# A change to a kernel

A Trainium2 kernel in raw Bass. Each change is traced through the code before it is run; then its result is given, and at the end why.

## The inputs

From the reference program:

~~~python
kernel_name = 'mk_adaln_d1_jaxref_r8_2bd802'
~~~

The reference program's inputs, by name, type and shape:

~~~text
L0_attn_x: float32 [8, 512, 128]
L0_attn_Wqkv: float32 [384, 128]
L0_attn_bqkv: float32 [384]
L0_attn_Wout: float32 [128, 128]
L0_attn_bout: float32 [128]
L0_attn_gamma: float32 [128]
L0_attn_beta: float32 [128]
L0_ffn_ln1_w: float32 [128]
L0_ffn_ln1_b: float32 [128]
L0_ffn_w_qkv: float32 [128, 384]
L0_ffn_w_proj: float32 [128, 128]
L0_ffn_ln2_w: float32 [128]
L0_ffn_ln2_b: float32 [128]
L0_ffn_gate_w: float32 [128, 8]
L0_ffn_gate_b: float32 [8]
L0_ffn_w1: float32 [8, 128, 512]
L0_ffn_w2: float32 [8, 512, 128]
L0_c: float32 [8, 128]
L0_wmod: float32 [128, 768]
~~~

## The kernel

This version passes the check below. Parts that the changes do not touch are left out, as marked.

~~~python
import concourse.bass as bass
from concourse import mybir
from contextlib import ExitStack
import math
F32 = mybir.dt.float32
BF16 = mybir.dt.bfloat16
I32 = mybir.dt.int32
U32 = mybir.dt.uint32
ALU = mybir.AluOpType
ACT = mybir.ActivationFunctionType
AX = mybir.AxisListType.X
P = 128
B = 8
L = 512
D = 128
H = 16
E = D // H
C = L // P
T = B * C
NE = 8
HID = 4 * D
HC = HID // P
MT = T + NE - 1
G = 4
GH = H // G
VW = 32
S = H // 2
KR = 6 * E
HALF = P // 2
# ... lines 30 to 32 left out
HS = D + NE
LAG = 2
Q_PART = (0, 0, 0, 1, 1, 2)
K_PART = (0, 1, 2, 0, 1, 0)
LIN_HALF = [(p // GH) % 2 for p in range(H)]
# ... lines 38 to 48 left out
C_LEFT = C_FIRST + NE
# ... lines 50 to 53 left out
def adaln_kernel(nc, x, wqkv, bqkv, wout, bout, gamma, beta, ln1_w, ln1_b, w_qkv, w_proj,
# ... lines 55 to 62 left out
    with top:
        def sb(name, shape, dt=F32, ctx=top):
            return ctx.enter_context(nc.sbuf_tensor(name, shape, dt))
        k.bank = [top.enter_context(nc.psum_tensor(f"bank{i}", [P, 4 * P], F32)) for i in range(4)]
# ... lines 67 to 71 left out
        k.h_all = sb("h_all", [P, (T + LAG) * HS])
        k.h_tiles = k.h_all[:].rearrange("p (t s) -> p t s", s=HS)
        k.qs = [sb(f"q_stack{i}", [P, S, L], BF16) for i in range(2)]
        k.ks = [sb(f"k_stack{i}", [P, S, L], BF16) for i in range(2)]
# ... lines 76 to 81 left out
        k.w1_all, k.w2_all = arena[:, 0:NE * HID], arena[:, NE * HID:2 * NE * HID]
# ... lines 83 to 86 left out
        k.ident = k.cst[:, C_ID:C_ID + P]
# ... lines 88 to 95 left out
        k.gatew = sb("gatew", [P, NE])
# ... lines 97 to 100 left out
        k.rows = sb("rows", [P, 2 * D])
        k.BV, k.BO = k.rows[:, 0:D], k.rows[:, D:2 * D]
        k.gateb = sb("gateb", [P, NE])
# ... lines 104 to 106 left out
        def tiles(ap, n):
            return ap.rearrange("p (c d) -> p c d", c=n)
# ... lines 109 to 114 left out
        k.tiles, k.rep = tiles, rep
# ... lines 116 to 124 left out
def small_loads(nc, sp, k, sem):
    def row(ap, n):
        return ap.rearrange("(o d) -> o d", o=1).to_broadcast([P, n])
    loads = [
        (k.BO, row(k.bout, D)),
        (k.gatew[:], k.gate_w),
        (k.gateb[:], row(k.gate_b, NE)),
# ... lines 132 to 149 left out
def wait(eng, sem, value):
    if isinstance(value, int) and value <= 0:
        return
    eng.wait_ge(sem, value)
def store_parts(sp, dst, parts, stored):
    sp.dma_start(dst.rearrange("z p l -> p z l"), parts[:]).then_inc(stored, 16)
STACK_LOADS = [(side, half, i) for i in range(3) for side in range(2) for half in range(2)]
N_STACK = len(STACK_LOADS) * 16
def load_stack(eng, k, dram, u, b, side, half, i, loaded):
    n, first = 3 - i, HALF * half + E * (0, 3, 5)[i]
    dst = (k.ks if side else k.qs)[u][first:first + E * n].rearrange("p s l -> p (s l)")
    src = dram[b].rearrange("(z i) (h e s) l -> z h e i s l", z=2, h=2, e=E)[side, half].rearrange(
# ... lines 162 to 177 left out
def attention(nc, k):
    with ExitStack() as ctx, ExitStack() as early:
# ... lines 180 to 183 left out
        qs, ks, vp, ones = k.qs, k.ks, k.vp, k.ones
# ... lines 185 to 213 left out
        d_den, d_on, d_ot = d([C, H]), d([C, D]), d([C, 2 * D])
        gatew, shift = d([NE]), d([P])
        half, cen, sq, gy = d([D]), d([D]), d([D]), d([D])
        nm, ve, rs = d([1]), d([1]), d([1])
        st4, mv4 = d([C, 6]), d([C, 2])
        ve4, nm4, rs4, nb4 = d([C]), d([C]), d([C]), d([C])
        rows_out = k.tiles(k.a_space[:, 5504 - 3 * D * C:], C)
        h = k.h_tiles
        d_nt = k.fq_all[:].rearrange("p (u g q) -> p u g q", u=2, g=G)
        pt = k.places.rearrange("p (r x h f) -> p r x h f", r=2, x=2, h=2)
# ... lines 224 to 269 left out
            return a[:, b * W + c * D:b * W + (c + 1) * D]
        def h_of(b):
            return k.h_tiles[:, b * C:(b + 1) * C, 0:D]
        def row(vector, b):
            return k.rep(k.mod4[:, vector + b * D:vector + (b + 1) * D], C)
        def feature(b, z):
            return k.fq_all[:, b * L:(b + 1) * L] if z == 0 else a_fk[:]
        STEPS = range(-3, B + 1)
        d_s_vp = sem("d_values")
        d_s_m, d_s_mr, d_s_mt, d_s_mc = sem("d_max_scores"), sem("d_maxima"), sem("d_maxima_turned"), sem("d_maxima_copied")
        d_s_row = [sem(f"d_maxima_rows{i}") for i in range(2)]
        d_s_s, d_s_e, d_s_pv, d_s_ne = sem("d_scores"), sem("d_probs"), sem("d_values_summed"), sem("d_numerators_out")
        d_s_ft, d_s_fr, d_s_fo = sem("d_turned"), sem("d_reciprocals"), sem("d_normalised")
        d_s_fb, d_s_fe, d_s_fp, d_s_fh = sem("d_turned_back"), sem("d_output_copied"), sem("d_projected"), sem("d_y_ready")
        d_s_gw, d_s_gp, d_s_gb = sem("d_gate_weights"), sem("d_gate_shift_product"), sem("d_gate_bias")
        d_s_pl, d_s_xn, d_s_xy = sem("d_pool_step"), sem("d_last_normed"), sem("d_rows_ready")
        d_s_st, d_s_mv, d_s_ve = sem("d_end_stats"), sem("d_end_means"), sem("d_end_variances")
        d_s_nm, d_s_rt, d_s_nb = sem("d_end_means_turned"), sem("d_end_rstd"), sem("d_end_shift")
# ... lines 288 to 305 stand in the diff
        def weights_in(eng, z):
            with nc.allow_non_contiguous_dma("columns of biases"):
                for half in range(2):
                    rows_of = k.wqkv[z * D:(z + 1) * D, :].rearrange("(s h e) d -> h e s d", h=2, e=E)
                    bias_of = k.bqkv[z * D:(z + 1) * D].rearrange("(s h e o) -> h e s o", h=2, e=E, o=1)
                    eng.dma_start(wl_raw[64 * half:64 * half + 64, z, :], rows_of[half]).then_inc(w_s_l, 16)
                    eng.dma_start(k.bq2[64 * half:64 * half + 64, z:z + 1], bias_of[half]).then_inc(w_s_l, 16)
        with nc.Block() as block:
            @block.sync
            def _(sp):
                def rows(n):
                    sp.wait_ge(d_s_mc, n + 1)
                    u, g = (n // G) % 2, n % G
                    for half in range(2):
                        r = HALF * half + KR
                        sp.dma_start(qs[u][r:r + 1, 2 * g:2 * g + 2, :], mt[8 * half:8 * half + 8, n % 2, :]
                                     ).then_inc(d_s_row[n % 2], 16)
                def store(f):
                    sp.wait_ge(d_s_xy, f + 1)
                    if f >= END:
                        sp.wait_ge(d_s_xl, f - END + 1)
                    else:
                        sp.wait_ge(d_s_xn, f + 1)
                    sp.dma_start(k.rows_dram[f * P:(f + 1) * P, :], rows_out[:, f % C]).then_inc(k.s_rs[f % C], 16)
# ... lines 330 to 342 left out
                def x_in(first, n, loaded):
                    sp.dma_start(k.tiles(k.x_all[:], T)[:, first * C:(first + n) * C, :],
# ... lines 345 to 363 left out
                for s in STEPS:
                    a, b = s + 1, s - 3
                    if has(a):
# ... lines 367 to 375 left out
                        if a == 0:
# ... lines 377 to 379 left out
                            for u in range(2):
                                for half in range(2):
                                    r = HALF * half + KR
                                    sp.dma_start(ks[u][r:r + 1, :, :], ones[:]).then_inc(w_s_o, 16)
# ... lines 384 to 390 left out
                    if s == B:
                        rows(0)
                    if has(b):
                        softmax_parts_out(b)
                for n in range(NB):
                    b, g = n // G, n % G
                    if n + 1 < NB:
                        rows(n + 1)
# ... lines 399 to 402 left out
                    if G < n < 2 * G - 1:
                        for e in range(NE // 2):
                            weights((n - G - 1) * NE // 2 + e)
# ... lines 406 to 409 left out
                    if n >= G + LAG:
                        store(n - G - LAG)
                for f in range(END - LAG, T):
# ... lines 413 to 416 left out
            def _(pool):
# ... lines 418 to 436 left out
                def x_shifted(b):
                    x = k.tiles(of(k.x_all, b), C)
                    pool.tensor_tensor(x, x, row(k.B_OF, b), ALU.add).then_inc(c_s_z, 1)
                def x_ready(b):
                    x, t = of(k.x_all, b), k.tiles(c_t[:], C)
# ... lines 442 to 445 left out
                    pool.tensor_tensor(x, x, c_t[:], ALU.add).then_inc(c_s_x, 1)
                def h_ready(b):
                    t = k.tiles(c_t[:], C)
# ... lines 449 to 451 left out
                    pool.tensor_tensor(h_of(b), t, row(k.SB_OF, b), ALU.add).then_inc(c_s_h, 1)
# ... lines 453 to 484 left out
                def total(src):
                    w = D // 2
                    while w:
                        done(pool.tensor_tensor(half[:, 0:w], src[:, 0:w], src[:, w:2 * w], ALU.add))
                        after()
                        src, w = half, w // 2
                def row_rest(f):
                    row, gb = rows_out[:, f % C], k.gb_all[:, f // C * D:(f // C + 1) * D]
# ... lines 493 to 495 left out
                    pool.tensor_tensor(row[:, 2 * D:3 * D], k.x_all[:, f * D:(f + 1) * D], gy[:], ALU.add
                                       ).then_inc(d_s_xy, 1)
                def rows_of(f):
                    y = h[:, f, 0:D]
                    pool.wait_ge(d_s_fh, f + 1)
                    wait(pool, d_s_xn, f)
                    wait(pool, d_s_xy, f)
                    total(y)
                    done(pool.tensor_scalar(nm[:], half[:, 0:1], -1.0 / D, None, ALU.mult))
                    after()
                    done(pool.tensor_scalar(cen[:], y, nm[:], None, ALU.add))
# ... lines 507 to 510 left out
                    done(pool.tensor_scalar(ve[:], half[:, 0:1], 1.0 / D, LN_EPS, ALU.mult, ALU.add))
# ... lines 512 to 514 left out
                    wait(pool, d_s_fb, f - C + LAG + 1 if f >= C else 0)
                    wait(pool, k.s_rs[f % C], 16 * (f // C))
                    pool.tensor_scalar(rows_out[:, f % C, 0:D], cen[:], rs[:], None, ALU.mult).then_inc(d_s_xn, 1)
# ... lines 518 to 555 left out
                done(pool.tensor_scalar(gatew[:], k.gatew[:], k.lnw[:, 2:3], None, ALU.mult))
# ... lines 557 to 567 left out
                for n in range(G, NB):
# ... lines 569 to 572 left out
                rows_of(END - 1)
                pool.wait_ge(d_s_ve, 1)
                pool.tensor_scalar(nm4[:], mv4[:, :, 0], -1.0, None, ALU.mult).then_inc(d_s_nm, 1)
# ... lines 576 to 579 left out
                for f in range(END, T):
# ... lines 581 to 584 left out
            def _(pe):
                def products(g):
# ... lines 587 to 591 left out
                    for j in range(GH):
                        for gg in range(2):
                            p = GH * (2 * hp + gg) + j
                            rows = slice(HALF * LIN_HALF[p], HALF * LIN_HALF[p] + KR)
                            last = pe.matmul(b_at[gg][:, j * P:(j + 1) * P],
                                             ks[u][rows, LIN_SLOT[p], c * P:(c + 1) * P],
                                             qs[u][rows, LIN_SLOT[p], c * P:(c + 1) * P], start=True, stop=True)
# ... lines 599 to 624 left out
                def turn(q):
                    pe.wait_ge(s_nt, q + 1)
                    wait(pe, s_on, q)
                    for g in range(G):
                        last = pe.transpose(b_tr[:, g * P:(g + 1) * P], nt[:, q % 2, g * P:(g + 1) * P], k.ident)
                    last.then_inc(s_tr, 1)
                def turn_back(q):
                    pe.wait_ge(s_on, q + 1)
                    wait(pe, s_yc, q)
                    pe.transpose(b_oy[:, 0:P], on[:, q % 2, :], k.ident).then_inc(s_ot, 1)
# ... lines 635 to 646 left out
                def a_turn(a):
                    pe.wait_ge(a_s_xn, a + 1)
                    wait(pe, c_s_r1, 2 * (a - 5) + 1)
                    for c in range(C):
                        last = pe.transpose(b_x[:, c * P:(c + 1) * P], a_xn[:, c * D:(c + 1) * D], k.ident)
# ... lines 652 to 672 left out
                def a_key_turn(a):
                    pe.wait_ge(a_s_ph, 2 * a + 2)
                    for c in range(C):
                        last = pe.transpose(b_y[:, c * P:(c + 1) * P], a_fk[:, c * P:(c + 1) * P], k.ident)
                    last.then_inc(a_s_kt, 1)
                def c_turn(b):
# ... lines 679 to 682 left out
                    for c in range(C):
                        last = pe.transpose(b_x[:, c * P:(c + 1) * P], c_xn[:, c * D:(c + 1) * D], k.ident)
# ... lines 685 to 702 left out
                def max_scores(m, x, bank):
                    b, g = m // G, m % G
                    if g == 0 and x == 0:
                        pe.wait_ge(k.s_stk[b % 2], (B // 2 + b // 2 + 1) * N_STACK)
                    qt, half, slot = x // 4, x % 2, 2 * g + x // 2 % 2
                    rows = half_rows(half, 0)
                    pe.matmul(bank[:], qs[b % 2][rows, slot, qt * P:(qt + 1) * P], ks[b % 2][rows, slot, :],
                              start=True, stop=True).then_inc(d_s_m, 1)
                def turn_maxima(m, bank):
                    pe.wait_ge(d_s_mr, m * 16 + 16)
                    pe.transpose(bank[0:4 * C, 0:P], mx[:, m % 2, :], k.ident).then_inc(d_s_mt, 1)
                def scores(n, kt, i):
                    u, g, x, half = (n // G) % 2, n % G, i // 2, 1 - i % 2
                    if n == 0 and kt == 0:
                        if i == 0:
                            pe.wait_ge(c_s_ht, LATE[0] + 1)
                        elif i == 1:
                            pe.wait_ge(c_s_vc, LATE[0])
                        elif i == 2:
                            pe.wait_ge(c_s_r1, 2 * LATE[0])
# ... lines 723 to 731 stand in the diff
                    pe.wait_ge(d_s_e, n * 16 + 4 * kt + 4)
                    if kt == 0:
                        wait(pe, d_s_ne, n)
                        if g == 0:
                            pe.wait_ge(d_s_vp, (b + 1) * C)
                    for q in range(GH):
                        last = pe.matmul(b_num[VW * q:VW * q + E + 1, :], vp[b % 2][:, kt, GH * g + q, :],
                                         pt[:, kt % 2, q % 2, q // 2, :],
                                         start=(kt == 0), stop=(kt == C - 1), tile_position=(0, VW * q),
                                         skip_group_check=True)
                    last.then_inc(d_s_pv, 1)
                def d_turn(f, bank):
                    u, c = (f // G) % 2, f % G
                    pe.wait_ge(d_s_ne, f // G * G + G)
                    for g in range(G):
                        last = pe.transpose(bank[:, g * P:(g + 1) * P], d_nt[:, u, g, c * P:(c + 1) * P], k.ident)
                    last.then_inc(d_s_ft, 1)
                def d_turn_back(f, bank):
                    pe.wait_ge(d_s_fo, f + 1)
                    last = pe.transpose(bank[:, 0:P], d_on[:, f % C, :], k.ident)
                    if gated(f):
                        pe.wait_ge(d_s_xn, f - LAG + 1)
                        last = pe.transpose(bank[:, P:2 * P], rows_out[:, (f - LAG) % C, 0:D], k.ident)
                    last.then_inc(d_s_fb, 1)
                def d_project(f, bank):
                    pe.wait_ge(d_s_fe, f + 1)
                    last = pe.matmul(bank[:, 0:P], d_ot[:, f % C, 0:D], k.wproj[:], start=True, stop=True)
                    if gated(f):
                        last = pe.matmul(bank[:, P:P + NE], d_ot[:, f % C, D:2 * D], gatew[:], start=True, stop=True)
                    last.then_inc(d_s_fp, 1)
                def gate_shift(bank):
                    pe.wait_ge(d_s_gw, 1)
                    pe.matmul(bank[:, 0:NE], shift[:], k.gatew[:], start=True, stop=True).then_inc(d_s_gp, 1)
                def early_maximum(m):
                    if m == 0:
                        pe.wait_ge(s_am, 2 * B * NL)
                    elif m == 18:
                        pe.wait_ge(s_on, B * C)
                    elif m == 19:
                        pe.wait_ge(s_yc, B * C)
                    wait(pe, d_s_mr, m - 1 if m < 18 else m - 3 if m > 19 else 0)
                    max_scores(m // 16, m % 16, early_bank(m))
                def late_turn(b, bank):
                    pe.wait_ge(c_s_n[2], b + 1)
                    for c in range(C):
                        last = pe.transpose(bank[:, c * P:(c + 1) * P], c_xn[:, c * D:(c + 1) * D], k.ident)
# ... lines 778 to 788 left out
                def bank_of_late_piece(n, kt):
                    if n == 0 and kt == 0:
                        pe.wait_ge(d_s_mr, 2 * 16)
                    elif n == 0:
                        pe.wait_ge(c_s_p1, 2 * LATE[0] + kt - 1)
                    elif n == 1 and kt == 0:
                        pe.wait_ge(c_s_vc, LATE[0] + 1)
                    elif n == 1 and kt == 2:
                        pe.wait_ge(d_s_gb, 1)
                    elif n == 2 and kt == 2:
                        pe.wait_ge(c_s_ht, LATE[1] + 1)
                    elif n == 2 and kt == 3:
                        pe.wait_ge(c_s_p1, 2 * LATE[1] + 1)
                    elif n == 3 and kt == 0:
                        pe.wait_ge(c_s_p1, 2 * LATE[1] + 2)
                    elif n == 3 and kt == 2:
                        pe.wait_ge(c_s_vc, LATE[1] + 1)
                def maximum(n, kt, j):
                    m = (n + 2) * 16 + 4 * kt + j
                    if j < 3:
                        pe.wait_ge(d_s_mr, m - 2)
                    elif n < G and kt != 1:
                        bank_of_late_piece(n, kt)
                    elif kt == 1:
                        pe.wait_ge(d_s_mc, n + 2)
                    elif kt == 2 and n >= G:
                        pe.wait_ge(d_s_fo, n - G + 1)
                    elif kt == 3 and n >= G:
                        pe.wait_ge(d_s_fe, n - G + 1)
                    elif kt == 0 and n > G:
                        pe.wait_ge(d_s_fh, n - G)
# ... lines 820 to 832 stand in the diff
                    elif n:
# ... lines 834 to 840 stand in the diff
                        turn_maxima(n + 1, bank)
                    elif n == 0 and kt == 1:
                        late_query(LATE[0], bank)
                    elif n == 0 and kt == 2:
                        late_key(LATE[0], bank)
                    elif n == 0 and kt == 3:
                        late_value(LATE[0], bank)
                    elif n == 1 and kt == 1:
                        gate_shift(bank)
                    elif n == 2 and kt == 1:
                        late_turn(LATE[1], bank)
                    elif n == 2 and kt == 2:
                        late_query(LATE[1], bank)
                    elif n == 2 and kt == 3:
                        late_key(LATE[1], bank)
# ... lines 856 to 863 stand in the diff
                pe.wait_ge(w_s_v, SILU)
                pe.wait_ge(w_s_k, 32)
                pe.transpose(k.bank[1][:, 0:B], c_silu, k.ident[0:B, 0:B]).then_inc(w_s_t, 1)
                pe.wait_ge(w_s_l, 16 * 8)
                for z in range(2):
                    pe.transpose(k.bank[0][:, z * P:(z + 1) * P], wl_raw[:, z, :], k.ident).then_inc(w_s_t, 1)
                pe.wait_ge(w_s_v, CT)
                for j in range(2):
                    last = pe.matmul(k.bank[2][:, j * B:(j + 1) * B], wm[:, j * D:(j + 1) * D], ct,
                                     start=True, stop=True)
                last.then_inc(w_s_m, 1)
                for s in STEPS:
                    for d in range(NL):
                        g = s * NL + d
                        if s == -2 and d == 2:
                            pe.wait_ge(w_s_b, 16 * 5)
                            pe.transpose(k.bank[4][:, 0:P], wl_raw[:, 2, :], k.ident).then_inc(w_s_t, 1)
                        if s == -2 and d == 5:
                            pe.matmul(k.bank[3][0:B, :], ct, wm[:, 2 * D:NM * D], start=True, stop=True
                                      ).then_inc(w_s_m, 1)
                        if s == -1 and d == 5:
                            pe.wait_ge(w_s_v, WO)
                            pe.transpose(k.bank[0][:, 3 * P:4 * P], wo_pos, k.ident).then_inc(w_s_t, 1)
# ... lines 887 to 922 left out
                        if unit(g + 1):
                            products(g + 1)
                        if unit(g):
                            numerators(g)
                        if s == B:
                            for m in range(4 * d, 4 * d + 4):
                                early_maximum(m)
                            if d == 4:
                                pe.wait_ge(s_nt, B * C)
                                turn_maxima(0, b_num)
                for n in range(NB):
                    for kt in range(C):
                        step(n, kt)
                values(NB - 1, C - 1)
                for f in range(NB - G, NB):
                    wait(pe, d_s_fh, NB - G)
                    d_turn(f, ring[f % C])
                for f in range(NB - G, NB):
# ... lines 941 to 954 stand in the diff
                def masked(g):
                    dve.wait_ge(s_at, g + 1)
                    wait(dve, s_nm, g - 1)
                    for gg in range(2):
                        dve.tensor_tensor(b_am[:, g % 2, gg], k.tiles(b_at[gg][:], GH), k.rep(k.causal, GH),
                                          ALU.mult).then_inc(s_am, 1)
                def state_masked(b):
                    dve.wait_ge(s_sm, b + 1)
                    w = H * (E + 1)
                    for c in range(C - 1):
                        last = dve.tensor_tensor(spad[b % 2][:, c, :].rearrange("p (h w) -> p h w", h=H)[:, :, 0:E + 1],
                                                 b_z[:, c * w:(c + 1) * w].rearrange("p (h w) -> p h w", h=H),
                                                 k.hmask.unsqueeze(2).to_broadcast([P, H, E + 1]), ALU.mult)
                    last.then_inc(s_sp, 1)
                def normalise(q):
                    dve.wait_ge(s_tr, q + 1)
                    heads = b_tr[:].rearrange("p (h w) -> p h w", h=H)
                    dve.reciprocal(den[:, q % 2, :], heads[:, :, E]).then_inc(s_rc, 1)
# ... lines 973 to 976 left out
                def output(q):
# ... lines 978 to 980 left out
                    dve.tensor_tensor(tile(k.v_all, q // C, q % C), b_oy[:, 0:P], k.BO, ALU.add).then_inc(s_yc, 1)
                def stats(src, b, st, mv, ve, s_st, s_mv, s_ve, s_nb):
                    for c in range(C):
                        dve.bn_stats(st[:, c, :], tile(src, b, c)).then_inc(s_st, 1)
# ... lines 985 to 987 left out
                    for c in range(C):
                        dve.bn_aggr(mv[:, c, :], st[:, c, :]).then_inc(s_mv, 1)
                    dve.wait_ge(s_mv, C * (b + 1))
                    dve.tensor_scalar(ve, mv[:, :, 1], LN_EPS, None, ALU.add).then_inc(s_ve, 1)
# ... lines 992 to 997 left out
                def silu():
                    dve.wait_ge(w_s_e, 1)
                    done(dve.tensor_scalar(c_exp, c_exp, 1.0, None, ALU.add))
# ... lines 1001 to 1008 left out
                def positions(dst, src, half):
                    done(dve.tensor_copy(
                        dst.rearrange("p (a h f) -> p a h f", a=2, h=2)[:, :, half, :].rearrange("p a (j e) -> p a j e", e=E),
                        src.rearrange("p (a j h e) -> p a j h e", a=2, h=2, e=E)[:, :, :, half, :]))
                def projection_weights():
# ... lines 1014 to 1017 left out
                    done(dve.tensor_scalar(k.ca1t[:], k.bank[2][:, B:2 * B], 1.0, None, ALU.add))
                    assert step[0] == QUERY
                    dve.wait_ge(w_s_l, 16 * 8)
                    done(dve.tensor_scalar(k.bq2[:, 2:4], k.bq2[:, 0:2], FEAT_EPS, None, ALU.add))
                    dve.wait_ge(w_s_k, 32)
                    done(dve.reduce_sum(k.den_row[:], k.ident[:, E::VW], AX))
# ... lines 1024 to 1028 left out
                    for half in range(2):
                        positions(k.BV, bv_raw, half)
# ... lines 1031 to 1033 left out
                def modulations():
# ... lines 1035 to 1040 left out
                    for half in range(2):
                        positions(wo_pos, wo_raw, half)
                    after()
                    done(dve.tensor_scalar(sgn, sgn, -1.0, None, ALU.add))
# ... lines 1045 to 1054 left out
                    for z in range(2):
                        for half in range(2):
                            done(dve.tensor_copy(
                                k.wsm[:, z * D + 64 * half:z * D + 64 * half + 64].rearrange("p (e s) -> p s e", e=E),
                                ws_raw[:, z * D:(z + 1) * D].rearrange("p (s h e) -> p s h e", h=2, e=E)[:, :, half, :]))
                    for half in range(2):
                        done(dve.tensor_copy(
                            k.wsm[:, 2 * D:3 * D].rearrange("p (g h j e) -> p g h j e", g=G, h=2, e=E)[:, :, half],
                            ws_raw[:, 2 * D:3 * D].rearrange("p (g j h e) -> p g j h e", g=G, h=2, e=E)[:, :, :, half, :]))
# ... lines 1064 to 1071 left out
                def c_stats(b, m):
                    if m == 0:
                        dve.wait_ge(s_yc, C * (b + 1))
                    elif m == 1:
# ... lines 1076 to 1080 left out
                def a_relu(a, z):
                    dve.wait_ge(a_s_ex, 2 * a + z + 1)
                    dve.tensor_scalar(feature(a, z), (b_x, b_y)[z][:], k.bq2[:, 2 + z:3 + z], FEAT_EPS,
                                      ALU.add, ALU.max).then_inc(a_s_rl, 1)
                def a_feature(a, z):
                    dve.wait_ge(a_s_rl, 2 * a + z + 1)
                    dve.scalar_tensor_tensor(feature(a, z), a_ex[:, z, :], 1.0, feature(a, z), ALU.min, ALU.add
# ... lines 1088 to 1092 left out
                def a_values(a):
                    dve.wait_ge(a_s_v, a + 1)
                    dve.tensor_tensor(k.tiles(of(k.v_all, a), C), k.tiles(b_z[:], C), k.rep(k.BV, C), ALU.add
# ... lines 1096 to 1101 left out
                def maximum(m, x, bank):
                    qt, jj, half = x // 4, x // 2 % 2, x % 2
                    col = half * 8 + jj * 4 + qt
                    dve.wait_ge(d_s_m, m * 16 + x + 1)
                    dve.reduce_max(mx[:, m % 2, col:col + 1], bank[:], AX).then_inc(d_s_mr, 1)
# ... lines 1107 to 1113 left out
                def add(f, bank):
                    dve.wait_ge(d_s_fp, f + 1)
                    y = h[:, f, 0:HS if gated(f) else D]
                    dve.tensor_tensor(y, y, bank[:, 0:HS if gated(f) else D], ALU.add).then_inc(d_s_fh, 1)
# ... lines 1118 to 1120 left out
                def gate_bias(bank):
                    dve.wait_ge(d_s_gp, 1)
                    dve.tensor_tensor(h[:, LAG:T + LAG, D:HS], k.rep(bank[:, 0:NE], T), k.rep(k.gateb[:], T), ALU.add
# ... lines 1124 to 1175 left out
                            a_rest(s + 2, 1)
                        if s == B:
                            for m in range(4 * d, 4 * d + 4):
                                maximum(m // 16, m % 16, early_bank(m))
                for n in range(NB):
                    for kt in range(C):
                        if n + 2 < NB:
                            for j in range(4):
                                maximum(n + 2, 4 * kt + j, ring_bank(n, kt, j))
                                if j == 1:
                                    late_piece(n, kt)
                        if n < 2 and kt == 1:
                            c_stats(LATE[1], n + 1)
                        if kt == 3 and n == G:
                            dve.wait_ge(d_s_gb, 1)
                        if kt == 1 and n >= G:
                            d_normalise(n - G, ring_bank(n, kt, 4))
                        if kt == 3 and n >= G:
# ... lines 1194 to 1212 stand in the diff
                    act.wait_ge(s_nm, 2 * q + 2)
                    wait(act, s_tr, q - 1)
                    act.activation(nt[:, q % 2, :], b_nm[:], ACT.Identity, bias=k.den_eps[:]).then_inc(s_nt, 1)
                def output_out(q):
                    act.wait_ge(s_ot, q + 1)
                    act.activation(ot[:, q % 2, :], b_oy[:, 0:P], ACT.Copy).then_inc(s_oc, 1)
                def values(b):
                    act.wait_ge(a_s_vc, b + 1)
                    if b == 0:
                        act.wait_ge(w_s_f, 3)
                    wait(act, s_nm, NL * (b - 1))
                    act.activation(vp[b % 2][:, :, :, 0:E], of(k.v_all, b).rearrange("p (c h e) -> p c h e", c=C, h=H),
                                   ACT.Copy).then_inc(s_vp, 1)
                def a_normed(a):
                    act.wait_ge(a_s_nb, a + 1)
                    wait(act, a_s_tr, a)
                    for c in range(C):
                        last = act.activation(a_xn[:, c * D:(c + 1) * D], tile(k.x_all, a, c), ACT.Identity,
                                              bias=a_nb[:, c:c + 1], scale=a_rs[:, c:c + 1])
                    last.then_inc(a_s_xn, 1)
                def a_h_out(a):
# ... lines 1234 to 1236 left out
                    act.activation(a_ht[:], b_x[:], ACT.Identity, bias=k.sat[:, a:a + 1], scale=k.ca1t[:, a:a + 1]
                                   ).then_inc(a_s_ht, 1)
                def a_exp(a, z):
                    act.wait_ge(a_s_pj, 2 * a + z + 1)
                    act.activation(a_ex[:, z, :], (b_x, b_y)[z][:], ACT.Exp, bias=k.bq2[:, z:z + 1]).then_inc(a_s_ex, 1)
                def a_first_part(a, z):
                    act.wait_ge(a_s_ph, 2 * a + z + 1)
                    wait(act, a_s_ps, 16 * a)
                    act.activation(a_parts[:, 3 * z, :], feature(a, z), ACT.Copy).then_inc(a_s_p1, 1)
                def a_second_part(a, z):
                    act.wait_ge(a_s_r1, 2 * a + z + 1)
                    act.activation(a_parts[:, 3 * z + 1, :], a_r1[:, z, :], ACT.Copy).then_inc(a_s_p2, 1)
                def a_key_out(a):
                    act.wait_ge(a_s_kt, a + 1)
                    act.activation(h_of(a), k.tiles(b_y[:], C), ACT.Copy).then_inc(a_s_kc, 1)
                def c_normed(b, m):
# ... lines 1253 to 1255 left out
                    elif m == 2:
                        wait(act, c_s_tr, b)
                    for c in range(C):
                        last = act.activation((c_xn if m == 2 else c_t)[:, c * D:(c + 1) * D],
                                              tile((k.v_all, k.x_all, k.h_all)[m], b, c), ACT.Identity,
                                              bias=c_nb[:, m, c:c + 1], scale=c_rs[:, m, c:c + 1])
                    last.then_inc(c_s_n[m], 1)
                def c_h_out(b):
                    if b == 0:
                        act.wait_ge(w_s_sm, N_SMALL)
                    act.wait_ge(c_s_tr, b + 1)
                    act.activation(c_ht[:], b_x[:], ACT.Identity, bias=k.lnw[:, 1:2], scale=k.lnw[:, 0:1]
                                   ).then_inc(c_s_ht, 1)
                def c_first_part(b, z):
                    act.wait_ge(c_s_pj, 2 * b + z + 1)
                    wait(act, c_s_ps, 16 * b)
                    act.activation(c_parts[:, 3 * z, :], (b_x, b_z)[z][:], ACT.Copy).then_inc(c_s_p1, 1)
                def c_second_part(b, z):
                    act.wait_ge(c_s_r1, 2 * b + z + 1)
                    act.activation(c_parts[:, 3 * z + 1, :], c_r1[:, z, :], ACT.Copy).then_inc(c_s_p2, 1)
                def c_values_out(b):
                    act.wait_ge(c_s_v, b + 1)
                    act.activation(of(k.v_all, b), b_y[:], ACT.Copy).then_inc(c_s_vc, 1)
                def probs(n, kt, i):
                    x, half = i // 2, 1 - i % 2
                    s = n * 16 + kt * 4 + i
# ... lines 1282 to 1288 stand in the diff
                    act.activation(mt[:, m % 2, :], bank[0:4 * C, 0:P], ACT.Copy, scale=-1.0).then_inc(d_s_mc, 1)
                def d_output_out(f, bank):
                    act.wait_ge(d_s_fb, f + 1)
                    n = 2 * D if gated(f) else D
                    act.activation(d_ot[:, f % C, 0:n], bank[:, 0:n], ACT.Copy).then_inc(d_s_fe, 1)
                def d_numerators_out(n):
                    act.wait_ge(d_s_pv, n * C + C)
                    act.activation(d_nt[:, (n // G) % 2, n % G, :], b_num[:], ACT.Copy).then_inc(d_s_ne, 1)
                def late_out(b, z, bank):
                    act.wait_ge(c_s_pj, 2 * b + z + 1)
                    act.activation(late_f[:, 2 * (b - LATE[0]) + z, :], bank[:], ACT.Copy).then_inc(c_s_p1, 1)
                def late_values_out(b, bank):
                    act.wait_ge(c_s_v, b + 1)
                    act.activation(of(k.v_all, b), bank[:], ACT.Copy).then_inc(c_s_vc, 1)
                def late_h_out(b, bank):
                    act.wait_ge(c_s_tr, b + 1)
                    act.activation(c_ht[:], bank[:], ACT.Identity, bias=k.lnw[:, 1:2], scale=k.lnw[:, 0:1]
                                   ).then_inc(c_s_ht, 1)
                def late_piece(n, kt, i):
                    if i == 1 and n == 0 and kt == 2:
                        late_out(LATE[0], 0, ring_bank(0, 1, 4))
                    elif i == 1 and n == 0 and kt == 3:
                        late_out(LATE[0], 1, ring_bank(0, 2, 4))
                    elif i == 1 and n == 1 and kt == 0:
                        late_values_out(LATE[0], ring_bank(0, 3, 4))
                    elif i == 1 and n == 2 and kt == 2:
                        late_h_out(LATE[1], ring_bank(2, 1, 4))
                    elif i == 1 and n == 2 and kt == 3:
                        late_out(LATE[1], 0, ring_bank(2, 2, 4))
                    elif i == 1 and n == 3 and kt == 0:
                        late_out(LATE[1], 1, ring_bank(2, 3, 4))
                    elif i == 1 and n == 3 and kt == 2:
                        late_values_out(LATE[1], ring_bank(3, 1, 4))
                    elif i == 3 and n == 0 and kt == 2:
                        c_normed(LATE[1], 1)
                    elif i == 3 and n == 1 and kt == 3:
# ... lines 1325 to 1327 left out
                act.activation(c_exp, c_raw, ACT.Exp, scale=-1.0).then_inc(w_s_e, 1)
                for s in STEPS:
                    for d in range(NL):
# ... lines 1331 to 1335 left out
                        if d == 0:
# ... lines 1337 to 1340 left out
                            if s == -1:
                                act.wait_ge(w_s_m, 2)
                                act.activation(mrow[:, 2, :], k.bank[3][0:B, 2 * D:3 * D], ACT.Copy, bias=1.0
                                               ).then_inc(w_s_mr, 1)
                                act.activation(mrow[:, 3, :], k.bank[3][0:B, D:2 * D], ACT.Copy).then_inc(w_s_mr, 1)
# ... lines 1346 to 1385 left out
                            if has(s + 3) and s != -2:
                                a_normed(s + 3)
                            if has(s + 2) and s > -1:
                                a_key_out(s + 2)
                            if has(s - 2) and s < B:
                                c_first_part(s - 2, 0)
                for n in range(NB):
                    for kt in range(C):
                        for i in range(4):
                            probs(n, kt, i)
                            if n < G:
                                late_piece(n, kt, i)
                            if i == 2 and kt == 0 and n:
                                d_numerators_out(n - 1)
                            if i == 1 and kt == 1 and n + 1 < NB:
                                maxima_out(n + 1, ring_bank(n, 0, 4))
                            if i == 1 and kt == 3 and n >= G:
                                d_output_out(n - G, ring_bank(n, 2, 4))
# ... lines 1404 to 1417 stand in the diff
XIN = 18
FIRST_GATHERS = 14
def route(nc, k):
    with ExitStack() as ctx:
        def sb(name, shape, dt=F32):
            return ctx.enter_context(nc.sbuf_tensor(name, shape, dt))
        def sem(name):
            return ctx.enter_context(nc.semaphore(name))
        mx = sb("f_mx", [P, T])
        eq = sb("f_eq", [P, T, NE])
        oh = sb("f_onehot", [P, T, NE])
        mask, sums = sb("f_mask", [P, NE, T]), sb("f_sums", [P, NE, T])
        later = sb("f_later", [P, P])
        over = sb("f_over", [P, NE, T])
        used = sb("f_used", [P, NE])
        end = sb("f_ends", [P, NE])
        base = sb("f_base", [P, NE])
        row = sb("f_row", [P, T, NE])
        place = sb("f_place", [P, T])
        past = sb("f_past", [P, MT, NE])
# ... lines 1438 to 1465 left out
        b_t = [k.bank[2 * R3 + i] for i in range(2)]
# ... lines 1467 to 1470 left out
        FIRST = k.cst[:, C_FIRST:C_FIRST + NE]
# ... lines 1472 to 1481 left out
        def expert_of(eng, j):
            return eng.value_load(expert_i[0:1, j:j + 1], min_val=0, max_val=NE - 1)
        with nc.Block() as block:
            @block.vector
            def _(dve):
# ... lines 1487 to 1492 left out
                def turned_out(j):
                    dve.wait_ge(s_t, j + 1)
                    wait(dve, s_up, j - R4 + 1)
                    dve.tensor_scalar(xt[j % R4], b_t[j % 2][:, 0:P], k.lnw[:, 2:3], k.lnw[:, 3:4], ALU.mult, ALU.add
                                      ).then_inc(s_xt, 1)
                def result(j):
# ... lines 1499 to 1503 left out
                    dve.tensor_tensor(yo[j], gated[j % R3], xin[j % XIN][:, 2 * D:3 * D], ALU.add).then_inc(s_yo, 1)
                lg = k.h_tiles[:, LAG:T + LAG, D:HS]
                done(dve.reduce_max(mx[:], lg, AX))
                after()
                done(dve.tensor_tensor(eq[:], lg, across(mx[:], NE), ALU.is_equal))
# ... lines 1509 to 1513 left out
                dve.tensor_tensor(oh[:], eq[:], across(mx[:], NE), ALU.is_equal).then_inc(s_oh, 1)
                dve.wait_ge(s_pr, 1)
                dve.wait_ge(s_mk, 3)
                done(dve.tensor_tensor_scan(flat(sums[:]), flat(mask[:]), k.bank[1][:, 0:T * NE], 0.0, ALU.mult, ALU.add))
                after()
                count = sums[:, :, T - 1]
                done(dve.tensor_tensor(over[:], across(count, T), k.rep(STARTS[:, 0:T], NE), ALU.is_gt))
# ... lines 1521 to 1523 left out
                done(dve.tensor_tensor_scan(end[:], k.cst[:, C_ONES:C_ONES + NE], used[:], 0.0, ALU.mult, ALU.add))
# ... lines 1525 to 1529 left out
                done(dve.tensor_tensor(row[:], k.tiles(k.bank[0][:, 0:T * NE], T), sums[:].rearrange("p e t -> p t e"),
                                       ALU.add))
                after()
                done(dve.tensor_tensor(row[:], row[:], k.rep(base[:], T), ALU.add))
# ... lines 1534 to 1538 left out
                done(dve.tensor_scalar(begin[:], place[:], -(P - 1) / 2, COARSE, ALU.add, ALU.add))
                after()
                done(dve.tensor_scalar(begin[:], begin[:], -COARSE, None, ALU.add))
# ... lines 1542 to 1549 left out
                done(dve.tensor_tensor(past[:], across(INDEX[:, 0:MT], NE), k.rep(end[:], MT), ALU.is_ge))
# ... lines 1551 to 1553 left out
                done(dve.tensor_scalar(expert[:], expert[:], float(NE - 1), None, ALU.min))
# ... lines 1555 to 1557 left out
                done(dve.tensor_scalar(token[:], k.bank[2][:, MT:2 * MT], -float(P), float(T * P), ALU.mult, ALU.add))
                after()
                done(dve.tensor_tensor(token[:], token[:], k.bank[2][:, 0:MT], ALU.add))
# ... lines 1561 to 1574 left out
            def _(act):
                act.wait_ge(s_in, 1)
                act.activation(ids[:, :, 0, :], inside, ACT.Copy, scale=ROW).then_inc(s_id, 1)
                def weights(j):
                    e = expert_of(act, j)
                    wait(act, s_up, j - R4 + 1)
                    act.activation(w1c[j % R4], k.w1_all[:, bass.ds(e * HID, HID)], ACT.Copy).then_inc(s_w1, 1)
# ... lines 1582 to 1585 left out
                act.wait_ge(k.s_w, 16 * 2 * NE)
# ... lines 1587 to 1623 left out
            def _(pe):
                pe.wait_ge(s_oh, 1)
                pe.wait_ge(s_mk, 3)
                pe.matmul(k.bank[1][:, 0:T * NE], k.cst[:, C_ONES:C_ONES + P], oh[:].rearrange("p t e -> p e t"),
                          start=True, stop=True).then_inc(s_pr, 1)
                pe.matmul(k.bank[0][:, 0:T * NE], later[:], flat(oh[:]), start=True, stop=True).then_inc(s_pr, 1)
# ... lines 1630 to 1636 left out
                def turn(j):
                    pe.wait_ge(s_tr[j % XIN], j // XIN * 16 + 16)
                    wait(pe, s_xt, j - 1)
                    pe.transpose(b_t[j % 2][:, 0:P], xin[j % XIN][:, 0:D], k.ident).then_inc(s_t, 1)
# ... lines 1641 to 1656 left out
                pe.wait_ge(k.s_w, 16 * 2 * NE)
# ... lines 1658 to 1670 left out
def constants():
# ... lines 1672 to 1684 left out
    c[:, C_FIRST:C_FIRST + NE] = NE - np.arange(NE)
# ... lines 1686 to 1703 left out
~~~

## The check

Each version is built for the chip and then run in the instruction-level simulator with its race detector on. The run must end, and the outputs must be finite and agree with the reference within bounds. A version can fail by a data race, a semaphore race, a deadlock, NaN or inf, wrong values, a read of memory that it has not written, or a refusal by the build. The simulator fills memory that was never written with NaN and refuses most reads of bytes that still belong to an earlier tile.

## Change 1, to the kernel above

~~~diff
--- before.py
+++ after.py
@@ -288,18 +288,25 @@
         d_s_xl, d_s_xt, d_s_xc = sem("d_end_normed"), sem("d_end_turned"), sem("d_end_copied")
         d_s_lp, d_s_lo = sem("d_end_gate_products"), sem("d_end_logits")
         END = T - C
+        LAST = END - LAG
         ring = [k.bank[0], k.bank[1], k.bank[3], k.bank[4]]
         b_num = k.bank[2]
         b_s = [k.bank[5], k.bank[6], k.bank[7]]
+        b_t = b_s + ring[2:4]
         NB = B * G
         USES = 5
         SCALE = E ** -0.5
         def ring_bank(n, kt, use):
+            if n >= NB - 2:
+                return ring[kt % 2]
             return ring[((n * C + kt) * USES + use) % len(ring)]
+        def score_bank(s):
+            t = s - (NB - 2) * 16
+            return b_s[s % len(b_s)] if t < 0 else b_t[t % len(b_t)]
         def early_bank(m):
             return ring[m % 2 if m < 16 else m % len(ring)]
         def gated(f):
-            return LAG <= f < END + LAG
+            return LAG <= f < END
         def half_rows(half, extra):
             return slice(HALF * half, HALF * half + KR + extra)
         LATE = (B - 2, B - 1)
@@ -723,9 +730,16 @@
                     if kt == 0 and i == 0:
                         pe.wait_ge(d_s_row[n % 2], n // 2 * 32 + 32)
                     s = n * 16 + kt * 4 + i
-                    wait(pe, d_s_e, s - len(b_s) + 1)
+                    t = s - (NB - 2) * 16
+                    if t < len(b_s):
+                        wait(pe, d_s_e, s - len(b_s) + 1)
+                    elif t < len(b_t):
+                        pe.wait_ge(d_s_mr, NB * 16)
+                        pe.wait_ge(d_s_fh, NB - 2 - G)
+                    else:
+                        pe.wait_ge(d_s_e, s - len(b_t) + 1)
                     rows = half_rows(half, 1)
-                    pe.matmul(b_s[s % len(b_s)][:], ks[u][rows, 2 * g + x, kt * P:(kt + 1) * P],
+                    pe.matmul(score_bank(s)[:], ks[u][rows, 2 * g + x, kt * P:(kt + 1) * P],
                               qs[u][rows, 2 * g + x, :], start=True, stop=True).then_inc(d_s_s, 1)
                 def values(n, kt):
                     b, g = n // G, n % G
@@ -820,13 +834,17 @@
                     max_scores(n + 2, 4 * kt + j, ring_bank(n, kt, j))
                 def step(n, kt):
                     ahead = n + 2 < NB
-                    scores(n, kt, 0)
+                    if not ahead:
+                        for i in range(4):
+                            scores(n, kt, i)
+                    if ahead:
+                        scores(n, kt, 0)
                     if ahead:
                         maximum(n, kt, 0)
                         maximum(n, kt, 1)
-                    scores(n, kt, 1)
-                    scores(n, kt, 2)
                     if ahead:
+                        scores(n, kt, 1)
+                        scores(n, kt, 2)
                         maximum(n, kt, 2)
                     if kt:
                         values(n, kt - 1)
@@ -834,7 +852,7 @@
                         values(n - 1, C - 1)
                     if ahead:
                         maximum(n, kt, 3)
-                    scores(n, kt, 3)
+                        scores(n, kt, 3)
                     bank = ring_bank(n, kt, 4)
                     pe.wait_ge(d_s_mr, (n + 2) * 16 + 4 * kt + 1 if ahead else NB * 16)
                     if kt == 0 and n + 1 < NB:
@@ -856,8 +874,12 @@
                     elif n == 3 and kt == 1:
                         late_value(LATE[1], bank)
                     elif kt == 1 and n >= G:
+                        if n == NB - 1:
+                            pe.wait_ge(d_s_fh, n - G)
                         d_turn(n - G, bank)
                     elif kt == 2 and n >= G:
+                        if n == NB - 2:
+                            pe.wait_ge(d_s_mc, NB)
                         d_turn_back(n - G, bank)
                     elif kt == 3 and n >= G:
                         d_project(n - G, bank)
@@ -941,14 +963,24 @@
                     d_turn_back(f, ring[f % C])
                 for f in range(NB - G, NB):
                     d_project(f, ring[f % C])
+                for f in range(LAST, END):
+                    pe.wait_ge(d_s_xn, f + 1)
+                    last = pe.transpose(b_s[2][:, (f - LAST) * P:(f - LAST + 1) * P], rows_out[:, f % C, 0:D], k.ident)
+                last.then_inc(d_s_xt, 1)
+                pe.wait_ge(d_s_xc, 1)
+                for f in range(LAST, END):
+                    last = pe.matmul(b_s[1][:, (f - LAST) * NE:(f - LAST + 1) * NE], d_ot[:, f - LAST, D:2 * D], gatew[:],
+                                     start=True, stop=True)
+                last.then_inc(d_s_lp, 1)
                 for f in range(END, T):
                     c = f % C
                     pe.wait_ge(d_s_xl, f - END + 1)
                     last = pe.transpose(b_s[0][:, c * P:(c + 1) * P], rows_out[:, c, 0:D], k.ident)
                 last.then_inc(d_s_xt, 1)
-                pe.wait_ge(d_s_xc, 1)
-                for c in range(C):
-                    last = pe.matmul(b_s[1][:, c * NE:(c + 1) * NE], d_ot[:, c, D:2 * D], gatew[:], start=True, stop=True)
+                pe.wait_ge(d_s_xc, 2)
+                for f in range(END, T):
+                    last = pe.matmul(b_s[1][:, (f - LAST) * NE:(f - LAST + 1) * NE], d_ot[:, f % C, D:2 * D], gatew[:],
+                                     start=True, stop=True)
                 last.then_inc(d_s_lp, 1)
             @block.vector
             def _(dve):
@@ -1194,19 +1226,27 @@
                             add(n - G, ring_bank(n, kt, 4))
                 for f in range(NB - G, NB):
                     d_normalise(f, ring[f % C])
+                def end_stats(c):
+                    dve.wait_ge(d_s_fh, END + c + 1)
+                    dve.bn_stats(st4[:, c, :], h[:, END + c, 0:D]).then_inc(d_s_st, 1)
+                def end_means(c):
+                    dve.wait_ge(d_s_st, c + 1)
+                    dve.bn_aggr(mv4[:, c, :], st4[:, c, :]).then_inc(d_s_mv, 1)
                 for f in range(NB - G, NB):
                     add(f, ring[f % C])
-                for c in range(C):
-                    dve.wait_ge(d_s_fh, END + c + 1)
-                    dve.bn_stats(st4[:, c, :], h[:, END + c, 0:D]).then_inc(d_s_st, 1)
-                for c in range(C):
-                    dve.wait_ge(d_s_st, c + 1)
-                    dve.bn_aggr(mv4[:, c, :], st4[:, c, :]).then_inc(d_s_mv, 1)
+                    if f > END:
+                        end_stats(f - 1 - END)
+                    if f > END + 1:
+                        end_means(f - 2 - END)
+                end_stats(C - 1)
+                end_means(C - 2)
+                end_means(C - 1)
                 dve.wait_ge(d_s_mv, C)
                 dve.tensor_scalar(ve4[:], mv4[:, :, 1], LN_EPS, None, ALU.add).then_inc(d_s_ve, 1)
-                dve.wait_ge(d_s_lp, 1)
-                logits = h[:, END + LAG:T + LAG, D:HS]
-                dve.tensor_tensor(logits, logits, k.tiles(b_s[1][:, 0:C * NE], C), ALU.add).then_inc(d_s_lo, 1)
+                dve.wait_ge(d_s_lp, 2)
+                logits = h[:, LAST + LAG:T + LAG, D:HS]
+                dve.tensor_tensor(logits, logits, k.tiles(b_s[1][:, 0:(T - LAST) * NE], T - LAST), ALU.add
+                                  ).then_inc(d_s_lo, 1)
             @block.scalar
             def _(act):
                 def numerators_out(q):
@@ -1282,7 +1322,7 @@
                     act.wait_ge(d_s_s, s + 1)
                     if i == 0:
                         wait(act, d_s_pv, n * C + kt - 1)
-                    act.activation(pt[:, kt % 2, x, half, :], b_s[s % len(b_s)][:], ACT.Exp, scale=SCALE).then_inc(d_s_e, 1)
+                    act.activation(pt[:, kt % 2, x, half, :], score_bank(s)[:], ACT.Exp, scale=SCALE).then_inc(d_s_e, 1)
                 def maxima_out(m, bank):
                     act.wait_ge(d_s_mt, m + 1)
                     wait(act, d_s_row[m % 2], m // 2 * 32)
@@ -1404,14 +1444,17 @@
                 d_numerators_out(NB - 1)
                 for f in range(NB - G, NB):
                     d_output_out(f, ring[f % C])
+                act.wait_ge(d_s_xt, 1)
+                act.activation(d_ot[:, 0:END - LAST, D:2 * D], k.tiles(b_s[2][:, 0:(END - LAST) * P], END - LAST), ACT.Copy
+                               ).then_inc(d_s_xc, 1)
                 act.wait_ge(d_s_nb, 1)
-                act.wait_ge(d_s_fb, END + LAG)
                 for f in range(END, T):
                     c = f % C
                     act.wait_ge(k.s_rs[c], 16 * (f // C))
                     act.activation(rows_out[:, c, 0:D], h[:, f, 0:D], ACT.Identity, bias=nb4[:, c:c + 1],
                                    scale=rs4[:, c:c + 1]).then_inc(d_s_xl, 1)
-                act.wait_ge(d_s_xt, 1)
+                act.wait_ge(d_s_xt, 2)
+                act.wait_ge(d_s_lp, 1)
                 act.activation(d_ot[:, :, D:2 * D], k.tiles(b_s[0][:], C), ACT.Copy).then_inc(d_s_xc, 1)
 R3 = 3
 R4 = 4
~~~

### Trace

1. Hunks, in order.
 - Constants: `LAST`, `b_t` (five score banks), `ring_bank` for n >= NB-2, `score_bank`, `gated` cut to f < END.
 - `scores`: new waits on `d_s_e`, `d_s_mr`, `d_s_fh`, and a new target bank.
 - `step`: for the last two n, all four scores are issued first.
 - Tail of `step`: waits on `d_s_fh` and `d_s_mc`.
 - PE end: transposes of rows 26 and 27 into `b_s[2]`, gate products into `b_s[1]`, two counts each on `d_s_xt`, `d_s_xc`, `d_s_lp`.
 - DVE end: stats interleaved with `add`; six logit slots.
 - ACT: `score_bank(s)` in `probs`; a first copy into `d_ot`; the wait on `d_s_fb` removed.

2. Numbers: C=4, T=32, NB=32, G=4, END=28, LAST=26. `ring` is banks 0, 1, 3, 4; `b_s` is 5, 6, 7; `b_t` is 5, 6, 7, 3, 4. NB-2=30, so t = s-480. Since 480%3=0, t=0,1,2 go to 5, 6, 7, as the old rotation would. They wait for `d_s_e` >= s-2, which is exp s-3, the previous user of that bank. Closed for the first three.

3. Do t=3 (bank 3) and t=4 (bank 4) meet an older reader? For n=29 the ring index is (kt+use)%4. Bank 3 is last used by `d_turn_back(25)` at kt=2 and by the maximum at kt=3, j=3. Bank 4 is last used by `d_project(25)` at kt=3. `pe.wait_ge(d_s_mr, NB * 16)` is 512, all 32x16 maxima reduced. `pe.wait_ge(d_s_fh, NB - 2 - G)` is 26, so `add(25)` has read bank 4. `add(25)` follows `d_project(25)`, which waited for `d_s_fe` >= 26, so ACT has read bank 3. Both are free.

4. Middle and last: t=5 returns to bank 5 and waits for `d_s_e` >= s-4, which covers exp s-5, i.e. t=0. t=31 goes to b_t[1], previous user t=26, same rule. ACT reads the same `score_bank(s)`, so writer and reader agree.

5. Can issuing four scores before `values` lock PE against ACT? Step (30,0): t=0..2 need exps 477..479. Those need `d_s_pv` >= 118, i.e. values (29,1), issued at (29,2). t=3 needs `add(25)`, whose chain needs `d_output_out(25)`, run by ACT after probs(29,3,1); that score was issued in (29,3). ACT then runs probs(30,0,0..2) and `d_numerators_out(29)`, which waits for `d_s_pv` >= 120, i.e. values(29,3). PE issues that right after t=3, and t=3 waits on no later exp. Step (31,0): t=16..19 need exps up to t=14, which is (30,3,2), before `d_numerators_out(30)` in ACT order. At (30,3), t=12..15 need exps up to t=10, (30,2,2), which needs values(30,0), issued in (30,1). No cycle.

6. The two-bank ring for n=30, 31, taken use by use.
 - (30,0): `turn_maxima(31)` in bank 0, behind `d_s_mr` 512.
 - (30,1): `d_turn(26)` in bank 1. The old `d_turn(25)` reader was cleared by the `d_s_fo` >= 26 wait at (29,2), and the maxima by 512.
 - (30,2): `d_turn_back(26)` in bank 0, which `maxima_out(31)` reads. `pe.wait_ge(d_s_mc, NB)` is 32, the count after m=31. ACT runs it at (30,1,1), so it arrives.
 - (30,3): `d_project(26)` in bank 1, read by `d_normalise(26)`. PE waited for `d_s_fo` >= 27 in `d_turn_back(26)`.
 - (31,1): `d_turn(27)` in bank 1, read by `add(26)`; the new `d_s_fh` wait is 27.
 - (31,2): bank 0 read by `d_output_out(26)`; `d_project(26)` waited for `d_s_fe` >= 27.
 - (31,3): `d_s_fo` >= 28 already waited.
 
 Every reuse has its wait.

7. The final f=28..31 use banks 0, 1, 3, 4 again. Banks 3 and 4 hold scores of n = 31, and `values(31,3)` waits for `d_s_e` >= 512 before PE gets there. Bank 1 needs `add(27)`: the `d_s_fh` 28 wait. Bank 0 needs `d_output_out(27)`: `d_s_fe` >= 28 in `d_project(27)`. Ordered.

8. Does `gated` leave a token's logits unmade? Gated f is 2..27, covering rows 0..25. The end covers rows 26, 27 and 28..31. Logit slots LAST+LAG=28 to 33 are six; `b_s[1]` columns 0:48 are six times NE. Matmuls write (f-26)*8 for f=26..31, so all 48 columns are written. `add(28..31)` now touches only D columns, so no slot is added twice. The `start=True` matmuls in bank 6 clear bits, not data, as the Trainium skill's PSUM page states, and each product is a single matmul.

9. Removed `act.wait_ge(d_s_fb, END + LAG)`: it kept ACT from overwriting `rows_out` slots before PE had transposed rows 24..27. Rows 24 and 25 are transposed by `d_turn_back(26)` and (27). Rows 26 and 27 are transposed at the PE end behind `d_s_xn` >= 27 and 28. ACT now waits for `d_s_xt` >= 1, raised on the last of these; the TensorE page has matmuls completing in program order, so all four reads are over. The stores are still behind `k.s_rs[c]` 112 each. Covered.

10. `d_ot[:, 0:2, D:2D]` is overwritten by ACT's first copy. Earlier readers are `d_project(24)` and (25), before `d_s_xt` 1 on PE. The second copy overwrites slots 0 and 1 again: `act.wait_ge(d_s_lp, 1)` follows the first products. PE reads slots 0..3 after `d_s_xc` >= 2. Banks 5, 6, 7 have no exp left. The shapes [P,2,128] on both sides agree, and ACT may read PSUM.

11. End deadlock? ACT waits for `d_s_xt` 1 first. PE needs `d_s_xn` 28 from `rows_of(27)`, which needs `d_s_fh` 28, `d_s_fb` 26 and store(23), none dependent on ACT's tail. Pool then goes on to `d_s_ve`, which depends on DVE `add` and stats only. Pool lines 576 to 579 are left out but unaltered. PE then needs `d_s_xc` 1, which ACT gives without `d_s_nb`. The chain runs through.

12. DVE stats: f=29 runs stats 0, f=30 stats 1 and mean 0, f=31 stats 2 and mean 1, then stats 3 and means 2, 3. `end_stats(c)` waits for `d_s_fh` >= 29+c, already issued; `d_s_st` rises in c order, and `end_means(c)` waits for c+1. All four are counted in `d_s_mv`. The waits on 1 and 2 of `d_s_xt`, `d_s_xc` and `d_s_lp` each have one incrementing engine in order, so no count is ambiguous.

13. Weighing: no access is found unordered, no count falls short, and all new regions are written before being read. The riskiest new access is the score matmul at t=3 and 4 into banks 3 and 4, closed by `d_s_mr` 512 with `d_s_fh` 26; next is the removed `d_s_fb` wait, replaced by `d_s_xt` 1. The version is expected to pass.

Verdict before the run: it passes the check (chance of passing: 88 in 100).

### Result

The version passed the check. It also gave the right result on a Trainium2 chip.

## Why change 1 passed

A near version failed with a data race:

~~~text
PsumBankConflict: PSUM bank conflict (core 0): PE WRITE(pair0) and the earlier DVE READ(pair0) both use PSUM bank 4, partitions 0-31, and nothing orders them: the earlier instruction is DVE instruction #1259 and engine PE is only synchronized with DVE instructions through #1258.
Prior Instruction I-10037 : DVE TensorTensor wait:S[d_projected]>=26 out=[dt.float32@h_all_set+3400:[[4624, 128], [1, 136]]] in=[dt.float32@h_all_set+3400:[[4624, 128], [1, 136]], dt.float32@pair0_set:[[1024, 128], [1, 136]]] op=AluOpType.add  update:S[d_y_ready]++1
[cut]
~~~

From that version to this one:

~~~diff
--- before.py
+++ after.py
@@ -736,4 +736,5 @@
                     elif t < len(b_t):
                         pe.wait_ge(d_s_mr, NB * 16)
+                        pe.wait_ge(d_s_fh, NB - 2 - G)
                     else:
                         pe.wait_ge(d_s_e, s - len(b_t) + 1)
@@ -874,6 +875,10 @@
                         late_value(LATE[1], bank)
                     elif kt == 1 and n >= G:
+                        if n == NB - 1:
+                            pe.wait_ge(d_s_fh, n - G)
                         d_turn(n - G, bank)
                     elif kt == 2 and n >= G:
+                        if n == NB - 2:
+                            pe.wait_ge(d_s_mc, NB)
                         d_turn_back(n - G, bank)
                     elif kt == 3 and n >= G:
~~~

The easiest place to break is the widening of the score banks. `b_t = b_s + ring[2:4]` sends the fourth and fifth scores of n = 30 into banks 3 and 4, which the ring used until n = 29. Bank 4 was last written by `d_project(25)` and last read by `add(25)` on DVE.

`pe.wait_ge(d_s_mr, NB * 16)` covers the maxima; DVE issues `add(25)` after the last of them, so that count says nothing about it. `pe.wait_ge(d_s_fh, NB - 2 - G)` waits for 26, the count that `add(25)` itself raises.

The near version lacks this line, and its message shows the result: a PE write in bank 4 against a DVE TensorTensor that waits for `d_projected` >= 26 and updates `d_y_ready`, with PE synchronised one DVE instruction short. That instruction is `add(25)`; the PE instruction is not named, likely the score at t = 4.

The other two added waits guard the two-bank ring. `pe.wait_ge(d_s_mc, NB)` holds `d_turn_back(26)` off bank 0 until `maxima_out(31)` has read it. `pe.wait_ge(d_s_fh, n - G)` holds `d_turn(27)` off bank 1 until `add(26)` has read it. The run without them stopped earlier, so it does not show whether the lack of either would make a conflict. The rule, one engine at a time per bank and quadrant, comes from the message and the Trainium skill's PSUM page.

The trace in hindsight. The forecast was right. Step 3 decided it: it named bank 4, `add(25)` and the 26 on `d_s_fh`, which the near version's message confirms. Step 6 found the two other added waits and the reader each one covers.

Step 5 holds on a recount of this detail: "Those need `d_s_pv` >= 118, i.e. values (29,1), issued at (29,2)". Exps 477 to 479 are i = 1 to 3 of (29,3), behind the i = 0 wait of 29*4+3-1 = 118; values(29,1) makes the count 29*4+2 = 118, so the number stands, and the issue place stands too. 

Step 11 rests partly on left-out lines of Pool. The pass settles that doubt for the simulator, and the chip run gave the right result.

To carry over. When a change hands a PSUM bank from one rotation to another, find the bank's last reader or writer on each other engine and check that the new writer is ordered after it, as by waiting, directly or through a chain of waits, for a count which that very instruction or a later compute instruction or drain on the same engine raises, not only for one raised by an earlier instruction on that engine.
